# A change to a kernel

A Trainium2 kernel in raw Bass. Each change is traced through the code before it is run; then its result is given, and at the end why.

## The inputs

From the reference program:

~~~python
kernel_name = 'mk_recurrent_d2_jaxref_r8_415e50'
~~~

The reference program's inputs, by name, type and shape:

~~~text
L0_attn_x: float32 [8, 512, 128]
L0_attn_Wg: float32 [128, 128]
L0_attn_bg: float32 [128]
L0_attn_Wv: float32 [128, 128]
L0_attn_bv: float32 [128]
L0_attn_Wd: float32 [128, 128]
L0_attn_bd: float32 [128]
L0_ffn_macro_w: float32 [128, 4]
L0_ffn_micro_w: float32 [4, 128, 2]
L0_ffn_gate_w: float32 [8, 128, 256]
L0_ffn_up_w: float32 [8, 128, 256]
L0_ffn_down_w: float32 [8, 256, 128]
L1_attn_Wq: float32 [128, 128]
L1_attn_bq: float32 [128]
L1_attn_Wk: float32 [128, 128]
L1_attn_bk: float32 [128]
L1_attn_Wv: float32 [128, 128]
L1_attn_bv: float32 [128]
L1_attn_Wo: float32 [128, 128]
L1_attn_bo: float32 [128]
L1_ffn_gate_w: float32 [8, 128]
L1_ffn_w1: float32 [8, 128, 128]
L1_ffn_w2: float32 [8, 128, 128]
L1_ffn_w3: float32 [8, 128, 128]
L1_ffn_w1s: float32 [1, 128, 128]
L1_ffn_w2s: float32 [1, 128, 128]
L1_ffn_w3s: float32 [1, 128, 128]
~~~

## The kernel

This version passes the check below. Parts that the changes do not touch are left out, as marked.

~~~python
import math
from contextlib import ExitStack
import concourse.bass as bass
from concourse import mybir
ALU = mybir.AluOpType
ACT = mybir.ActivationFunctionType
AX_X = mybir.AxisListType.X
F32 = mybir.dt.float32
I32 = mybir.dt.int32
U32 = mybir.dt.uint32
F32R = mybir.dt.float32r
P = 128
SEQS = 8
TPS = 4
SEQ = TPS * P
TILES = SEQS * TPS
PARTS = 2
PSEQ = (3, 5)
PT = tuple(n * TPS for n in PSEQ)
P0 = (0, PT[0])
GROUPS = 4
EPG = 2
F0 = 256
FULL = PT[0] - GROUPS + 1
FT = TILES + GROUPS - 1
SORTED = FT
ROWS_AT = FULL
Y_FIRST = PT[0] + GROUPS
Y_TILES = (0, Y_FIRST, SORTED)
ZEROED = SORTED + SORTED % 2
STEPS = 11
ROW = P + EPG + 1
HC = EPG * F0 // P
E1 = 8
TOPK1 = 2
PAIRS = E1 // 2
W13 = 2 * E1 * P
W13S = W13 + 2 * P
UNITS = E1 + 1
SLOTS = 2 * UNITS
# ... lines 41 to 55 stand in the diff
SCORES_AT = (0, 0, 2, 2)
MASKED_AT = (1, 1, 3, 3)
FIRST_SCORES_AT = (5, 5, 6, 6)
FIRST_MASKED_AT = (6, 6, 7, 7)
KEYS_AT, STATE_AT = 3, 6
FIRST_KEYS_AT, FIRST_STATE_AT = 6, 8
KEY_BANKS = (2,) + (SEQS - 1) * (5,)
# ... lines 63 to 73 stand in the diff
C_BEFORE = C_TILE + FT
CONSTS = C_BEFORE + E1 * E1
def gated_recurrent_moe_two_layers(
    nc, x, consts, router0, attn0_w, attn0_b, gate_up0, down0,
    attn1_w, attn1_b, wo1, bo1, w13, w2, out,
):
    ctx = ExitStack()
    with ctx:
        def sb(name, shape, dt=F32):
            return ctx.enter_context(nc.sbuf_tensor(name, shape, dt))
        def sem(name):
            return ctx.enter_context(nc.semaphore(name))
        sorted_rows = nc.dram_tensor("sorted_rows", [ZEROED * P, ROW], F32, kind="Internal").ap()
        home_y = nc.dram_tensor("home_y", [(TILES + SORTED) * P + 1, P], F32, kind="Internal").ap()
# ... lines 88 to 90 left out
        y_t = home_y[1:TILES * P + 1].rearrange("(b t p) d -> b p t d", p=P, t=TPS)
        score_rows = nc.dram_tensor("score_rows", [2, TPS * E1, P], F32, kind="Internal").ap()
        ps = ctx.enter_context(nc.psum_tensor("ps", [P, 8, 512], F32))
        cst = sb("cst", [P, CONSTS])
        ident = cst[:, C_ID:C_ID + P]
        lower = cst[:, C_LOWER:C_LOWER + P]
        ones = cst[:, C_ONES:C_ONES + P]
        fall = cst[:, C_FALL:C_FALL + E1]
        r0 = sb("r0", [P, NR])
        a0w = sb("a0w", [P, 3 * P])
        a0b = sb("a0b", [P, 3])
        a0bh = sb("a0bh", [P, 3])
# ... lines 103 to 109 left out
        vg_w = sb("vg_w", [P, P + E1])
        bv_wo = sb("bv_wo", [P, P])
        bv_cols = sb("bv_cols", [P, P])
        minus_half = sb("minus_half", [P, TPS])
        zero_rows = sb("zero_rows", [P, 2 * ROW])
        warm = sb("warm", [P, 1])
        xa = sb("xa", [P, TILES, P])
        xnT = sb("xnT", [P, SEQS * SEQ])
        sorted_sb = sb("sorted_sb", [P, ROWS_AT + TILES, ROW])
        rows = sorted_sb[:, ROWS_AT:ROWS_AT + TILES, :]
# ... lines 120 to 127 stand in the diff
        st = sb("st", [P, TILES, 6])
        mv = sb("mv", [P, TILES, 2])
        var = sb("var", [P, TILES])
        rstd = sb("rstd", [P, TILES])
        most = max(PT)
        nmr = sb("nmr", [P, TILES])
        half = sb("half", [P, 1])
# ... lines 135 to 144 left out
        base = sb("base", [P, GROUPS])
        limit = sb("limit", [P, GROUPS])
        jump = sb("jump", [P, GROUPS])
        left = sb("left", [P, GROUPS])
        mixed = sb("mixed", [P, GROUPS])
        steps = sb("steps", [P, STEPS])
        step_by = sb("step_by", [1, STEPS])
        where = sb("where", [P, GROUPS, most])
# ... lines 153 to 159 stand in the diff
        tv = sb("tv", [P, 2, SEQ])
        sx_round = sb("sx_round", [P, 2, P], F32R)
        sx_rest = sb("sx_rest", [P, 2, P], F32R)
        dummy = sb("first_act", [P, 2])
        gy = sb("gy", [P, SEQ])
        st1 = sb("st1", [P, TPS, 6])
        mv1 = sb("mv1", [P, TPS, 2])
# ... lines 167 to 170 left out
        xn1T = sb("xn1T", [P, SEQ])
        exp_qk, relu_qk = tg, tv
        qT = sb("qT", [P, SEQ])
        kT = sb("kT", [P, SEQ])
# ... lines 175 to 188 left out
        gf = sb("gf", [P, SEQ])
        xc0_round = sb("xc0_round", [P, SEQ], F32R)
        xc0_rest = sb("xc0_rest", [P, SEQ], F32R)
# ... lines 192 to 204 left out
        at, w0_round = in_one_place(
            [[("at", [P, TPS, SEQ], F32)]], [("w0_round", [P, GROUPS * 2 * GU0], F32R)])
        w13_raw, w13_rest = in_one_place([[("w13_raw", [P, W13S], F32)]], [("w13_rest", [P, W13S], F32R)])
        sg0, xc1_round, xc1_rest = in_one_place(
            [[("sg0", [P, 2, 512], F32)]], [("xc1_round", [P, SEQ], F32R), ("xc1_rest", [P, SEQ], F32R)])
        xc_round, xc_rest = (xc0_round, xc1_round), (xc0_rest, xc1_rest)
        td, scan, w13_round, of = in_one_place(
            [[("td", [P, 2, SEQ], F32), ("scan", [P, 2, SEQ], F32)]],
            [("w13_round", [P, W13S], F32R), ("of", [P, SEQ], F32)])
        h0, h0T, gu = in_one_place(
            [[("h0", [P, 2, 512], F32), ("h0T", [P, 2, 512], F32)]], [("gu", [P, RING, 2, SEQ], F32)])
        HALF_E = E1 // 2 * SEQ
        spread = ((sorted_sb[:, 0:Y_FIRST, :].rearrange("p n c -> p (n c)")[:, 0:HALF_E], w0_raw[:, 0:HALF_E]),
                  (w0_raw[:, HALF_E:2 * HALF_E], w0d[:, 0:HALF_E]))
        names = """dummy_set warm ident_in consts_in attn0_in attn1_in experts0_in down0_in experts1_in zeroed zero_tile pool_const
# ... lines 220 to 232 stand in the diff
        o_stored = sem("o_stored")
        def wait(eng, name, value):
            if not (isinstance(value, int) and value <= 0):
                eng.wait_ge(s[name] if isinstance(name, str) else name, value)
        scattered = [sem(f"scattered{h}") for h in range(PARTS)]
        def part_of(q):
# ... lines 239 to 250 left out
        def _(sp):
            def load_x(q):
                sp.dma_start(xa[:, TPS * q:TPS * (q + 1), :], x_t[q]).then_inc(x_in[q], 16)
            load_x(0)
            load_x(1)
            sp.dma_start(ident, consts[:, C_ID:C_ID + P]).then_inc(s["ident_in"], 16)
            sp.dma_start(r0[:, :], router0).then_inc(s["ident_in"], 16)
            load_x(2)
            load_x(3)
            sp.dma_start(cst[:, C_LOWER:CONSTS], consts[:, C_LOWER:CONSTS]).then_inc(s["consts_in"], 16)
            load_x(4)
            sp.dma_start(a0w[:, :], attn0_w).then_inc(s["attn0_in"], 16)
            sp.dma_start(a0b[:, :], attn0_b).then_inc(s["attn0_in"], 16)
# ... lines 264 to 266 left out
            sp.wait_ge(s["zero_tile"], 1)
            sp.dma_start(sorted_rows.rearrange("(p n r) c -> p n (r c)", p=P, r=2),
                         zero_rows[:, :].unsqueeze(1).broadcast_to([P, ZEROED // 2, 2 * ROW])).then_inc(s["zeroed"], 16)
            for to, src in ((a1w, attn1_w), (a1b, attn1_b), (wo, wo1), (bo, bo1)):
                sp.dma_start(to[:, :], src).then_inc(s["attn1_in"], 16)
            sp.dma_start(w0_raw[:, :], gate_up0).then_inc(s["experts0_in"], 16)
            sp.dma_start(w0d[:, :], down0).then_inc(s["down0_in"], 16)
# ... lines 274 to 281 stand in the diff
                    sp.wait_ge(y_home[h], 16 * (Y_TILES[h + 1] - Y_TILES[h]))
                sp.dma_start(seq_of(ya, b), y_t[b]).then_inc(gathered[b], 16)
            def store_scores(k):
                sp.wait_ge(s["c_scoreT_out"], k + 1)
                sp.dma_start(score_rows[k % 2], scoreT[:, :]).then_inc(s["score_stored"], 16)
                sp.wait_ge(s["score_stored"], 16 * (k + 1))
            def spread_scores(k, half):
                rows_of = score_rows[k % 2].rearrange("r p -> (r p)")[half * HALF_E:(half + 1) * HALF_E]
                sp.dma_start(spread[k % 2][half], rows_of.unsqueeze(0).broadcast_to([P, HALF_E])).then_inc(spread_in[half], 16)
            def store_out(j, part=slice(0, TPS)):
                sp.dma_start(out_t[j][:, part, :], xa[:, TPS * j + part.start:TPS * j + part.stop, :]).then_inc(o_stored, 16)
# ... lines 293 to 296 left out
            sp.wait_ge(s["f_down"], SORTED)
            spread_scores(0, 1)
            load_y(PSEQ[0])
            for j in range(SEQS):
                if j > 0:
                    sp.wait_ge(s["m_xo"], j)
                    store_out(j - 1)
                if j + 1 < SEQS:
                    store_scores(j + 1)
                    if j > 0:
                        sp.wait_ge(s["m_free"], SLOTS * j)
# ... lines 308 to 312 left out
            for i in range(2):
                sp.wait_ge(s["m_xo"], SEQS + i)
                store_out(SEQS - 1, slice(2 * i, 2 * i + 2))
            sp.wait_ge(o_stored, 16 * (SEQS + 1))
        @block.gpsimd
        def _(pool):
            pool.memset(minus_half[:, :], -0.5).then_inc(s["pool_const"], 1)
            pool.memset(zero_rows[:, :], 0.0).then_inc(s["zero_tile"], 1)
            pool.memset(vo[:, :, :, P:P + 1], 1.0).then_inc(s["pool_const"], 1)
            pool.memset(half[:, :], 0.5).then_inc(s["pool_const"], 1)
# ... lines 323 to 334 stand in the diff
                for q in range(PSEQ[0]) if h == 0 else (SEQS - 1,):
                    normed_by(pool, q)
                for t in range(P0[h], P0[h] + PT[h]):
                    pool.indirect_dma_start(
                        sorted_rows, bass.IndirectOffsetOnAxis(ap=slot[:, t:t + 1], axis=0),
                        rows[:, t, :], None).then_inc(scattered[h], 16)
            scatter(0)
            scatter(1)
            def bring_home(n):
                pool.wait_ge(s["homes"], 1 if n < FULL else PARTS)
                pool.wait_ge(s["f_y"], n + 1)
# ... lines 346 to 348 left out
            def split_w13(i):
                p, rest = divmod(i, 2)
                c = slice(4 * P * p, min(4 * P * (p + 1), W13S))
# ... lines 352 to 383 left out
            pool.wait_ge(s["rec_scan"], SEQS)
            pool.wait_ge(s["experts1_in"], 16 * 3)
            for n in range(SORTED):
                if n == T_GY[0] + 1:
                    scales(0)
                if n == T_TURN - 1:
                    rest_of(0)
                if n == T_GY[1] + 4:
                    scales(1)
                bring_home(n)
                if SPLIT_AT <= n < SPLIT_AT + 2 * (PAIRS + 1):
                    split_w13(n - SPLIT_AT)
# ... lines 396 to 421 left out
        def _(act):
            act.wait_ge(s["dummy_set"], 1)
            nc.scalar.activation(dummy[:, 1:2], dummy[:, 0:1], ACT.Silu).then_inc(s["warm"], 1)
            def normalise(q):
                act.wait_ge(s["rstds"], q + 1)
                for t in range(TPS * q, TPS * (q + 1)):
                    last = nc.scalar.activation(rows[:, t, 0:P], xa[:, t, :], ACT.Identity, bias=nmr[:, t:t + 1],
                                                scale=rstd[:, t:t + 1])
                last.then_inc(s["normed_act"], 1)
            def xnT_out(q):
                act.wait_ge(s["turned"], q + 1)
                nc.scalar.copy(xnT[:, q * SEQ:(q + 1) * SEQ], ps[:, XN_BANKS[q], :]).then_inc(s["xnT_ready"], 1)
            def router_tanh(h):
                act.wait_ge(s["routed"], sum(PSEQ[:h + 1]))
                wait(act, "counted", h)
                nc.scalar.activation(th_r[:, 0:PT[h], :], ps[:, 7, 0:PT[h] * NR].rearrange("p (t r) -> p t r", r=NR),
                                     ACT.Tanh, scale=0.5).then_inc(s["scored"], 1)
            def rec_tanh(q):
                par = q % 2
                act.wait_ge(s["rec_mm"], q + 1)
                wait(act, "rec_scan", q - 1)
                nc.scalar.activation(td[:, par, :], ps[:, 3 * par + 2, :], ACT.Tanh, bias=a0bh[:, 2:3],
                                     scale=0.5).then_inc(s["rec_keep"], 1)
                nc.scalar.activation(tg[:, par, :], ps[:, 3 * par, :], ACT.Tanh, bias=a0bh[:, 0:1], scale=0.5)
                nc.scalar.activation(tv[:, par, :], ps[:, 3 * par + 1, :], ACT.Tanh,
                                     bias=a0b[:, 1:2]).then_inc(s["rec_act"], 1)
# ... lines 448 to 453 stand in the diff
            def round_w0(g):
                c = slice(2 * GU0 * g, 2 * GU0 * (g + 1))
                nc.scalar.copy(w0_round[:, c], w0_raw[:, c]).then_inc(s["w0_rounded"], 1)
            act.wait_ge(s["pool_const"], 5)
            normalise(0)
            xnT_out(0)
# ... lines 460 to 471 left out
            rec_tanh(0)
# ... lines 473 to 476 left out
            round_w0(0)
            rec_tanh(1)
            round_w0(1)
            rec_tanh(2)
            rec_out(0)
            round_w0(2)
# ... lines 483 to 491 stand in the diff
            def gate_silu(n, par):
                act.wait_ge(s["f_gate"], n + 1)
                wait(act, "f_h", n - 1)
                nc.scalar.activation(sg0[:, par, :], ps[:, par, :], ACT.Silu).then_inc(s["f_sg"], 1)
            def h0T_late(n):
                act.wait_ge(s["f_hT"], n + 1)
                nc.scalar.copy(h0T[:, n % 2, :], ps[:, 4, :]).then_inc(s["f_hTs"], 1)
            def result_late(n):
                act.wait_ge(s["f_down"], n + 1)
                bank = LAST_DOWN_BANK if n == SORTED - 1 else 6
                nc.scalar.copy(sorted_sb[:, n, 0:P], ps[:, bank, 0:P]).then_inc(s["f_y"], 1)
            def late_slot(n):
                gate_silu(n, n % 2)
                if n + 1 < SORTED:
# ... lines 506 to 514 left out
            def normalised(k):
                act.wait_ge(s["c_rstd"], 2 * (k + 1))
                wait(act, "c_turned", k)
                for t in range(TPS):
                    last = nc.scalar.activation(xn1[:, t, :], xa[:, TPS * k + t, :], ACT.Identity, bias=nmr1[:, t:t + 1],
                                                scale=rstd1[:, t:t + 1])
# ... lines 521 to 530 left out
            def relu(k, i, bank):
                act.wait_ge(s[("c_q", "c_k")[i]], k + 1)
                wait(act, "c_qkT", 2 * k)
                nc.scalar.activation(relu_qk[:, i, :], ps[:, bank, :], ACT.Relu, bias=a1b[:, i:i + 1])
                nc.scalar.activation(exp_qk[:, i, :], ps[:, bank, :], ACT.Relu, bias=a1bn[:, i:i + 1],
                                     scale=-1.0).then_inc(s["c_relu"], 1)
# ... lines 537 to 539 left out
            def feature_exp(k):
                act.wait_ge(s["c_relu"], 2 * (k + 1))
                nc.scalar.activation(exp_qk[:, :, :], exp_qk[:, :, :], ACT.Exp, scale=-1.0).then_inc(s["c_expq"], 1)
# ... lines 543 to 557 left out
                    wait(act, "m_h", E1 * (j - 1) + 6)
                    nc.scalar.activation(gu[:, 0, 0, :], ps[:, BANKS[0], :], ACT.Silu).then_inc(s["m_sg"], 1)
                else:
                    act.wait_ge(s["m_free"], SLOTS * j + 2 * e + 1)
                    nc.scalar.activation(gu[:, e % RING, 0, :], gu[:, e % RING, 0, :], ACT.Silu).then_inc(s["m_sg"], 1)
            def final_silu(j):
                act.wait_ge(s["m_y"], UNITS * (j + 1))
# ... lines 565 to 577 stand in the diff
                    gy_silu(0)
                if n == T_GY[1]:
                    gy_silu(1)
                if n == T_TURN - 1:
                    normalised(0)
                if n == T_TURN:
                    xn1T_out(0, 5)
                    round_of(0)
                if n == T_TURN + 3:
                    softmax_exp(0)
                if n == T_TURN + 4:
                    relu(0, 0, 5)
                if n == T_TURN + 5:
                    relu(0, 1, 5)
                if n == T_TURN + 6:
                    normalised(1)
                if n == T_TURN + 7:
                    scoreT_out(0, 5)
            h0T_late(SORTED - 1)
            xn1T_out(1, 2)
            result_late(SORTED - 2)
            result_late(SORTED - 1)
            act.wait_ge(s["f_h"], SORTED)
# ... lines 601 to 645 left out
            for i in range(2):
                c = slice(i * 2 * P, (i + 1) * 2 * P)
                nc.scalar.activation(gf[:, c], ps[:, 3, c], ACT.Silu).then_inc(s["m_gf"], 1)
        @block.tensor
        def _(pe):
            pe.wait_ge(s["zero_tile"], 1)
            def turn_xn(q):
# ... lines 653 to 655 left out
                for t in range(TPS):
                    last = pe.transpose(ps[:, XN_BANKS[q], t * P:(t + 1) * P], rows[:, TPS * q + t, 0:P], ident)
                last.then_inc(s["turned"], 1)
            def route(q):
# ... lines 660 to 662 left out
                for t in range(TPS * q, TPS * (q + 1)):
                    c = (t - P0[h]) * NR
                    last = pe.matmul(ps[:, 7, c:c + NR], xnT[:, t * P:(t + 1) * P], r0[:, :], start=True, stop=True)
                last.then_inc(s["routed"], 1)
            def place(h):
# ... lines 668 to 670 left out
                pe.wait_ge(s["scored"], h + 1)
                pe.matmul(ps[:, PLACE_BANKS[h], 0:GROUPS], lower, cum[:, :, PT[h] - 1], start=True, stop=True)
                pe.matmul(ps[:, PLACE_BANKS[h], GROUPS:2 * GROUPS], ones, cum[:, :, PT[h] - 1], start=True, stop=True).then_inc(s["placed"], 1)
            def rec_project(q):
                par = q % 2
                wait(pe, "rec_act", q - 1)
                for i in (2, 0, 1):
# ... lines 678 to 683 stand in the diff
                for t in range(TPS):
                    last = pe.transpose(ps[:, REC_BANKS[q], t * P:(t + 1) * P], scan[:, q % 2, t * P:(t + 1) * P], ident)
                last.then_inc(s["rec_turned"], 1)
            def fuse_weights():
                pe.wait_ge(s["attn1_in"], 16 * 4)
                pe.wait_ge(s["bias1_ready"], 1)
                pe.wait_ge(s["tot_out"], PARTS)
                pe.matmul(ps[:, 7, 0:P], a1w[:, 2 * P:3 * P], wo[:, :], start=True, stop=True)
                pe.matmul(ps[:, 7, P:2 * P], bv_cols[:, :], wo[:, :], start=True, stop=True).then_inc(s["fused"], 1)
# ... lines 693 to 702 left out
            rec_project(0)
# ... lines 704 to 709 left out
            turn_xn(6)
            route(5)
            turn_xn(7)
            route(6)
            route(7)
            pe.wait_ge(s["tot_out"], 1)
            rec_project(1)
# ... lines 717 to 727 stand in the diff
                return pe.snap(reg, min_val=0, max_val=(GROUPS - 1) * D0)
            def in_parts(bank, par, c):
                pe.matmul(bank, sx_round[:, par, :], w0_round[:, c], start=True, stop=False)
                pe.matmul(bank, sx_rest[:, par, :], w0_round[:, c], start=False, stop=False)
                return pe.matmul(bank, sx_round[:, par, :], w0_rest[:, c], start=False, stop=True)
            def gate(n, par):
                g = group_of(at_hand[par])
                pe.wait_ge(s["f_xr"], n + 1)
                in_parts(ps[:, par, :], par, bass.ds(g * (2 * GU0 // D0), GU0)).then_inc(s["f_gate"], 1)
            def up(n, par):
                g = group_of(at_hand[par])
                in_parts(ps[:, 2 + par, :], par, bass.ds(g * (2 * GU0 // D0) + GU0, GU0)).then_inc(s["f_up"], 1)
            def down(n, par):
                g = group_of(behind[par])
                pe.wait_ge(s["f_hTs"], n + 1)
                bank = LAST_DOWN_BANK if n == SORTED - 1 else 6
                if bank == 6:
                    wait(pe, "f_y", n)
# ... lines 746 to 748 left out
                last.then_inc(s["f_down"], 1)
            def turn_rows_late(n):
                pe.transpose(ps[:, 7, 0:P], sorted_sb[:, n, 0:P], ident).then_inc(s["f_turned"], 1)
            def turn_h0_late(n):
                pe.wait_ge(s["f_h"], n + 1)
                for c in range(HC):
                    last = pe.transpose(ps[:, 4, c * P:(c + 1) * P], h0[:, n % 2, c * P:(c + 1) * P], ident)
                last.then_inc(s["f_hT"], 1)
            def late_slot(n):
                par = n % 2
                gate(n, par)
                if n + 1 < SORTED:
                    turn_rows_late(n + 1)
                up(n, par)
                if n + 1 < SORTED:
# ... lines 764 to 774 left out
            def values(k, pair, bank):
                pe.wait_ge(s["c_xT"], k + 1)
                for t in (2 * pair, 2 * pair + 1):
                    o = (t % 2) * (P + E1)
                    last = pe.matmul(ps[:, bank, o:o + P + E1], xn1T[:, t * P:(t + 1) * P], vg_w[:, :], start=True, stop=True)
# ... lines 780 to 807 left out
            def attend(j):
# ... lines 809 to 812 left out
                for c in range(TPS):
                    o = (c % CHUNK) * (P + 1)
                    to, first = ps[:, (2, 5)[c // CHUNK], o:o + P + 1], c // CHUNK * CHUNK
                    if first > 0:
                        pe.matmul(to, qT[:, c * P:(c + 1) * P], state[:, :], start=True, stop=False)
                    for sr in range(first, c + 1):
# ... lines 819 to 821 left out
            def gate_up(j, u):
# ... lines 823 to 827 left out
                c = slice(c, c + P)
# ... lines 829 to 843 left out
            def turn_result(j, part=slice(0, TPS), bank=4):
                for t in range(part.start, part.stop):
                    last = pe.transpose(ps[:, bank, t * P:(t + 1) * P], gf[:, t * P:(t + 1) * P], ident)
                last.then_inc(s["m_gfT"], 1)
            pe.wait_ge(s["group_ready"], 1)
            pe.reg_load(at_hand[0], group[0:1, 0:1])
# ... lines 850 to 879 stand in the diff
                    pe.wait_ge(s["c_round"], 1)
                    values(0, 0, 5)
                if n == T_TURN + 2:
                    pe.wait_ge(s["c_lg"], 1)
                    values(0, 1, 5)
                if n == T_TURN + 3:
                    pe.wait_ge(s["c_lg"], 2)
                    query(0, 5)
                if n == T_TURN + 5:
                    pe.wait_ge(s["c_relu"], 1)
                    key(0, 5)
                if n == T_TURN + 6:
# ... lines 892 to 894 left out
            for u in range(AHEAD - 1):
                pe.wait_ge(s["f_sg"], SORTED - (SORTED - 1 + u) % 2)
                gate_up(0, u)
            down(SORTED - 2, SORTED % 2)
            turn_h0_late(SORTED - 1)
            turn_xn1(1, 2)
            gate_up(0, AHEAD - 1)
            down(SORTED - 1, 1 - SORTED % 2)
            for j in range(SEQS):
                k = j + 1
                for u in range(SLOTS):
# ... lines 906 to 911 left out
                    if j == 0:
                        if u == 2:
                            values(1, 0, 5)
                            pe.wait_ge(s["f_y"], SORTED)
# ... lines 916 to 962 left out
            for i in range(2):
                pe.wait_ge(s["m_gf"], SEQS + i)
                turn_result(SEQS - 1, slice(2 * i, 2 * i + 2), (4, 6)[i])
        @block.vector
        def _(dve):
            chain = [0]
            def link(ins):
                chain[0] += 1
                ins.then_inc(s["chain"], 1)
                dve.wait_ge(s["chain"], chain[0])
            nc.vector.memset(dummy[:, :], 0.0).then_inc(s["dummy_set"], 1)
            def stats(q):
                tiles = range(TPS * q, TPS * (q + 1))
                dve.wait_ge(x_in[q], 16)
                for t in tiles:
                    last = nc.vector.bn_stats(st[:, t, :], xa[:, t, :])
                link(last)
                for t in tiles:
                    last = nc.vector.bn_aggr(mv[:, t, :], st[:, t, :])
                link(last)
# ... lines 983 to 998 stand in the diff
            def groups(h):
                n = PT[h]
                to_groups = [P, n, GROUPS]
                sc, oh, macro = sc_r[:, 0:n, :], ohg[:, 0:n, :], sc_r[:, 0:n, 0:GROUPS]
                dve.wait_ge(s["scored"], h + 1)
                link(nc.vector.tensor_scalar(sc, th_r[:, 0:n, :], 0.5, 0.5, ALU.mult, ALU.add))
                link(nc.vector.tensor_reduce(best[:, 0:n], macro, AX_X, ALU.max))
                link(nc.vector.tensor_tensor(oh, macro, best[:, 0:n].unsqueeze(2).broadcast_to(to_groups), ALU.is_ge))
                link(nc.vector.tensor_tensor(oh, oh, fall[:, E1 - GROUPS:E1].unsqueeze(1).broadcast_to(to_groups), ALU.mult))
                link(nc.vector.tensor_reduce(best_e[:, 0:n], oh, AX_X, ALU.max))
# ... lines 1009 to 1012 left out
            def usable(h):
                n = PT[h]
                micro = sc_r[:, 0:n, GROUPS:NR].rearrange("p t (g e) -> p t g e", e=EPG)
# ... lines 1016 to 1022 left out
            def weights_of_groups(h):
                n = PT[h]
                micro = sc_r[:, 0:n, GROUPS:NR].rearrange("p t (g e) -> p t g e", e=EPG)
# ... lines 1026 to 1028 left out
                link(nc.vector.tensor_tensor(uw[:, 0:n, :, :], micro,
                                             us.unsqueeze(3).broadcast_to([P, n, GROUPS, EPG]), ALU.mult))
                nc.vector.tensor_reduce(rows[:, P0[h]:P0[h] + n, P:P + EPG], uw[:, 0:n, :, :].rearrange("p t g e -> p t e g"),
                                        AX_X, ALU.add)
# ... lines 1033 to 1036 left out
            group_no = cst[:, C_TILE:C_TILE + GROUPS]
            before, total = tot[:, 0:GROUPS], tot[:, GROUPS:2 * GROUPS]
            full_tiles = ends[:, GROUPS - 1:GROUPS]
            def full_bases():
                link(nc.vector.tensor_scalar(ntile[:, :], total, 1.0 / P, (P / 2 - 0.5) / P, ALU.mult, ALU.subtract))
                link(nc.vector.tensor_scalar(ntile[:, :], ntile[:, :], MAGIC, MAGIC, ALU.add, ALU.subtract))
                link(nc.vector.tensor_tensor_scan(ends[:, :], ones[:, 0:GROUPS], ntile[:, :], 0.0, ALU.mult, ALU.add))
                nc.vector.tensor_scalar(limit[:, :], ends[:, :], float(P), None, ALU.mult)
                nc.vector.tensor_tensor(jump[:, :], group_no, ends[:, :], ALU.subtract)
                link(nc.vector.tensor_tensor(base[:, :], ends[:, :], ntile[:, :], ALU.subtract))
                nc.vector.tensor_scalar(jump[:, :], jump[:, :], full_tiles, float(P), ALU.add, ALU.mult)
                link(nc.vector.scalar_tensor_tensor(base[:, :], base[:, :], float(P), before, ALU.mult, ALU.add))
                link(nc.vector.tensor_scalar(base[:, :], base[:, :], 1.0, None, ALU.subtract))
            def left_over():
                link(nc.vector.scalar_tensor_tensor(left[:, :], ntile[:, :], -float(P), total, ALU.mult, ALU.add))
                nc.vector.tensor_scalar(limit[:, :], group_no, full_tiles, float(P), ALU.add, ALU.mult)
                nc.vector.tensor_copy(steps[:, 0:GROUPS], ends[:, :])
                link(nc.vector.tensor_scalar(steps[:, GROUPS:2 * GROUPS], group_no, full_tiles, 1.0, ALU.add, ALU.add))
                link(nc.vector.tensor_tensor(mixed[:, :], limit[:, :], left[:, :], ALU.add))
                link(nc.vector.tensor_scalar(limit[:, :], limit[:, :], float(P), None, ALU.add))
            def last_bases():
                link(nc.vector.tensor_tensor(ntile[:, :], total, left[:, :], ALU.add))
                link(nc.vector.tensor_scalar(ntile[:, :], ntile[:, :], 1.0 / P, (P / 2 + 0.5) / P, ALU.mult, ALU.subtract))
                link(nc.vector.tensor_scalar(ntile[:, :], ntile[:, :], MAGIC, MAGIC, ALU.add, ALU.subtract))
# ... lines 1061 to 1063 left out
                link(nc.vector.tensor_tensor(base[:, :], mixed[:, :], before, ALU.add))
                nc.vector.tensor_tensor(jump[:, :], jump[:, :], group_no, ALU.subtract)
                link(nc.vector.tensor_scalar(base[:, :], base[:, :], 1.0, None, ALU.subtract))
                link(nc.vector.tensor_scalar(jump[:, :], jump[:, :], GROUPS - 1.0, float(P), ALU.add, ALU.mult))
                nc.vector.tensor_scalar(steps[:, 2 * GROUPS:STEPS], ends[:, 0:GROUPS - 1], steps[:, 2 * GROUPS - 1:2 * GROUPS],
                                        None, ALU.add)
            def slots(h):
                n = PT[h]
                to = [P, GROUPS, n]
                w, b = where[:, :, 0:n], beyond[:, :, 0:n]
                link(nc.vector.tensor_tensor(w, cum[:, :, 0:n], base[:, :].unsqueeze(2).broadcast_to(to), ALU.add))
# ... lines 1075 to 1078 left out
                link(nc.vector.tensor_reduce(slot_f[:, 0:n], w.rearrange("p g t -> p t g"), AX_X, ALU.add))
                nc.vector.tensor_copy(slot[:, P0[h]:P0[h] + n], slot_f[:, 0:n]).then_inc(s["slots_ready"], 1)
            def groups_of_tiles(first, stop, bounds, weights):
                n = stop - first
                to = [1, n, bounds.shape[1]]
                p = past[0:1, 0:n, 0:bounds.shape[1]]
                link(nc.vector.tensor_tensor(p, cst[0:1, C_TILE + first:C_TILE + stop].unsqueeze(2).broadcast_to(to),
                                             bounds.unsqueeze(1).broadcast_to(to), ALU.is_ge))
                link(nc.vector.tensor_tensor(p, p, weights.unsqueeze(1).broadcast_to(to), ALU.mult))
                link(nc.vector.tensor_reduce(group_f[:, 0:n], p, AX_X, ALU.add))
                nc.vector.tensor_copy(group[:, first:stop], group_f[:, 0:n]).then_inc(s["group_ready"], 1)
            def rec_value(q):
                par = q % 2
                dve.wait_ge(s["rec_act"], q + 1)
                nc.vector.scalar_tensor_tensor(tg[:, par, :], tg[:, par, :], 1.0, tv[:, par, :],
                                               ALU.add, ALU.mult).then_inc(s["rec_x"], 1)
            def rec_scan(q):
                par = q % 2
                dve.wait_ge(s["rec_x"], q + 1)
                dve.wait_ge(s["rec_keep"], 2 * q + 2)
                wait(dve, "rec_turned", q - 1)
                nc.vector.tensor_tensor_scan(scan[:, par, :], td[:, par, :], tg[:, par, :], 0.0,
                                             ALU.mult, ALU.add).then_inc(s["rec_scan"], 1)
            def rest_of_w0(g):
                dve.wait_ge(s["w0_rounded"], g + 1)
                c = slice(2 * GU0 * g, 2 * GU0 * (g + 1))
                nc.vector.tensor_tensor(w0_rest[:, c], w0_raw[:, c], w0_round[:, c].bitcast(F32),
                                        ALU.subtract).then_inc(s["w0_split"], 1)
            def normalise(q):
                dve.wait_ge(s["rstds"], q + 1)
                for t in range(TPS * q, TPS * (q + 1)):
                    last = nc.vector.tensor_scalar(rows[:, t, 0:P], xa[:, t, :], rstd[:, t:t + 1], nmr[:, t:t + 1],
# ... lines 1111 to 1116 left out
            normalise(2)
            dve.wait_ge(s["attn0_in"], 32)
            nc.vector.tensor_scalar(a0bh[:, :], a0b[:, :], 0.5, None, ALU.mult).then_inc(s["bias0_ready"], 1)
            stats(3)
            stats(4)
            stats(5)
            stats(6)
# ... lines 1124 to 1130 stand in the diff
            weights_of_groups(0)
            slots(0)
            dve.wait_ge(s["pool_const"], 5)
            groups_of_tiles(0, FULL, ends[0:1, 0:GROUPS - 1], step_by[:, 0:GROUPS - 1])
            left_over()
            dve.wait_ge(s["attn1_in"], 16 * 4)
            nc.vector.tensor_scalar(a1bn[:, :], a1b[:, 0:2], -1.0, None, ALU.mult)
            nc.vector.tensor_scalar(bv_cols[:, :], ones, a1b[:, 2:3], None, ALU.mult).then_inc(s["bias1_ready"], 1)
            rec_value(0)
            rec_scan(0)
            groups(1)
            usable(1)
            weights_of_groups(1)
            rec_value(1)
            rec_scan(1)
# ... lines 1146 to 1161 stand in the diff
                                        ALU.subtract).then_inc(s["f_xr"], 1)
            def hidden_late(n):
                par = n % 2
                dve.wait_ge(s["f_sg"], n + 1)
                wait(dve, "f_hT", n - 1)
                dve.wait_ge(s["f_up"], n + 1)
                for e in range(EPG):
                    c = slice(e * F0, (e + 1) * F0)
                    last = nc.vector.scalar_tensor_tensor(h0[:, par, c], sg0[:, par, c], sorted_sb[:, n, P + e:P + e + 1],
                                                          ps[:, 2 + par, c], ALU.mult, ALU.mult)
                last.then_inc(s["f_h"], 1)
            def late_slot(n):
                par = n % 2
                if n + 1 < SORTED:
# ... lines 1176 to 1194 left out
            def values_out(k, pair, bank):
# ... lines 1196 to 1199 left out
                nc.vector.tensor_tensor(vo[:, k % 2, 2 * pair:2 * pair + 2, 0:P], two[:, :, 0:P],
                                        bv_wo[:, :].unsqueeze(1).broadcast_to([P, 2, P]), ALU.add)
                nc.vector.tensor_copy(lg[:, 2 * pair:2 * pair + 2, :], two[:, :, P:P + E1]).then_inc(s["c_lg"], 1)
            def below_max(k):
                dve.wait_ge(s["c_lg"], 2 * (k + 1))
                link(nc.vector.tensor_reduce(rm[:, :], lg[:, :, :], AX_X, ALU.max))
                nc.vector.tensor_tensor(lg[:, :, :], lg[:, :, :], rm[:, :].unsqueeze(2).broadcast_to([P, TPS, E1]),
                                        ALU.subtract).then_inc(s["c_lgm"], 1)
            def ranks(k):
# ... lines 1209 to 1213 left out
                before = cst[:, C_BEFORE:CONSTS].unsqueeze(1).broadcast_to([P, TPS, E1 * E1])
                link(nc.vector.tensor_tensor(flat, flat, before, ALU.is_gt))
                link(nc.vector.tensor_reduce(rank[:, :, :], ahead[:, :, :, :], AX_X, ALU.add))
            def scored(k):
                dve.wait_ge(s["c_exp"], k + 1)
                link(nc.vector.tensor_reduce(rs[:, :], e1[:, :, :], AX_X, ALU.add))
# ... lines 1220 to 1222 left out
                wait(dve, "c_scoreT", k)
                nc.vector.scalar_tensor_tensor(score[:, :, :].rearrange("p e t -> p t e"), rank[:, :, :], float(TOPK1),
                                               pr[:, :, :], ALU.is_lt, ALU.mult).then_inc(s["c_scores"], 1)
            dve.wait_ge(sorted_in[0], 16)
            rest_of_rows(0, 0)
            homes_of(0, FULL)
            for n in range(SORTED):
# ... lines 1230 to 1242 stand in the diff
                        added(k)
                    if n == T_GY[k] + 1 + 3 * k:
                        stats1(k)
                    if n == T_GY[k] + 2 + 3 * k:
                        variances(k)
                if n == T_TURN + 1:
                    values_out(0, 0, 5)
                if n == T_TURN + 2:
                    values_out(0, 1, 5)
                    below_max(0)
                if n == T_TURN + 3:
                    ranks(0)
                if n == T_TURN + 5:
                    scored(0)
            def masked(j, sr):
# ... lines 1258 to 1261 left out
                nc.vector.tensor_tensor(at[:, sr, sr * P:sr * P + w], ps[:, SCORE_BANKS[sr], o:o + w],
                                        cst[:, C_CAUSAL:C_CAUSAL + w], ALU.mult).then_inc(s["c_at"], 1)
# ... lines 1264 to 1271 left out
            def attended(j, half):
                for c in (2 * half, 2 * half + 1):
# ... lines 1274 to 1276 left out
                if half:
# ... lines 1278 to 1283 left out
            def scaled(j, u):
# ... lines 1285 to 1292 left out
                c = (e - 1) % (E1 // 2) * SEQ
                nc.vector.tensor_tensor(gu[:, e % RING, part, :], ps[:, BANKS[u % RING], :],
                                        spread[j % 2][(e - 1) // (E1 // 2)][:, c:c + SEQ], ALU.mult).then_inc(s["m_free"], 1)
            def final(j, i=None):
                c = slice(0, SEQ) if i is None else slice(2 * P * i, 2 * P * (i + 1))
# ... lines 1298 to 1346 left out
            for i in range(2):
                link(final(SEQS - 1, i))
                c = slice(2 * P * i, 2 * P * (i + 1))
# ... lines 1350 to 1352 left out
def kernel(**inputs):
# ... lines 1354 to 1365 left out
    consts[:, C_TILE:C_TILE + FT] = np.arange(FT)
# ... lines 1367 to 1369 left out
    ge = lambda w: w.reshape(GROUPS, EPG, P, F0).transpose(2, 0, 1, 3).reshape(P, GROUPS, EPG * F0)
# ... lines 1371 to 1402 left out
~~~

## The check

Each version is built for the chip and then run in the instruction-level simulator with its race detector on. The run must end, and the outputs must be finite and agree with the reference within bounds. A version can fail by a data race, a semaphore race, a deadlock, NaN or inf, wrong values, a read of memory that it has not written, or a refusal by the build. The simulator fills memory that was never written with NaN and refuses most reads of bytes that still belong to an earlier tile. The race detector takes semaphore waits and drains, with what follows from them, as order. Queue order serves between TensorE's matmuls and transposes, except in the row-tile case below; on another engine it does not order a compute instruction's write after an earlier compute instruction's read, whatever the distance. It also counts as data races, when nothing orders them, two engines on one PSUM bank and 32-partition quadrant, reads included; two matmuls from different row tiles of one tiling mode into one bank and quadrant; and two Pool instructions in which different Q7 cores both read or both write the same 16 partitions, the cores being counted from each operand's start partition. A wait on an engine's compute instruction covers its earlier compute instructions. Most reads of SBUF or PSUM bytes last written under another tensor's name are refused, padding included.

## Change 1, to the kernel above

~~~diff
--- before.py
+++ after.py
@@ -41,15 +41,17 @@
 GU0 = EPG * F0
 D0 = HC * P
 NR = GROUPS + GROUPS * EPG
-T_GY = (20, 24)
-T_TURN = 24
+T_GY = (23, 27)
+T_TURN = 27
 XN_BANKS = (6, 5, 4, 6, 5, 6, 5, 6)
 PLACE_BANKS = (3, 7)
 ON_DVE = (1, 2)
-LATE = 2
-TURN_AFTER = (2, 4)
+LATE = 4
+EARLY = SEQS - LATE
+VISITS = 4
 WARM = 8
-REC_BANKS = (SEQS - LATE) * (6,) + LATE * (5,)
+REC_BANKS = EARLY * (6,) + LATE * (5,)
+SOON = FULL + 3
 BANKS = (0, 1, 7)
 CHUNK = TPS // 2
 SCORE_BANKS = (6, 6, 4, 4)
@@ -63,11 +65,11 @@
 RING = 3
 AHEAD = 3
 LAST_DOWN_BANK = 3
-SPLIT_AT = 2
+SPLIT_AT = VISITS * LATE + 2
 LN_EPS = 1e-5
 TOPK_EPS = 1e-9
 ATT_EPS = 1e-6
-MAGIC = float(1 << 23)
+MAGIC = float(3 << 22)
 C_ID, C_LOWER, C_CAUSAL, C_ONES = (i * P for i in range(4))
 C_FALL = C_CAUSAL + SEQ
 C_TILE = C_FALL + E1
@@ -120,8 +122,9 @@
         slot = sb("slot", [P, TILES], U32)
         home = sb("home", [P, SORTED], U32)
         home_f = sb("home_f", [P, SORTED])
+        token_no = sb("token_no", [P, SORTED])
         away = sb("away", [P, SORTED])
-        place_no = sb("place_no", [P, 1])
+        token_i = sb("token_i", [P, SORTED], I32)
         group = sb("group", [1, SORTED], I32)
         sT = sb("sT", [P, TILES, P])
         ya = xnT[:, :].rearrange("p (t d) -> p t d", d=P)
@@ -153,7 +156,7 @@
         beyond = sb("beyond", [P, GROUPS, most])
         slot_f = sb("slot_f", [P, most])
         group_f = sb("group_f", [1, SORTED])
-        past = sb("past", [P, SORTED, STEPS])
+        past = sb("past", [1, SORTED, STEPS])
         usum = sb("usum", [P, most, GROUPS])
         uw = sb("uw", [P, most, GROUPS, EPG])
         tg = sb("tg", [P, 2, SEQ])
@@ -220,13 +223,13 @@
             chain vars rstd_at rstds normed_act normed_dve turned xnT_ready routed scored
             counted placed tot_out slots_ready group_ready bias0_ready bias1_ready
             rec_mm rec_act rec_keep rec_x rec_scan rec_turned rec_out fused fused_out
-            w0_rounded w0_split f_turned f_xT f_xr f_gate f_up f_sg f_h f_hT f_hTs f_down f_y
+            numbered late_mm rec_gate w0_rounded w0_split f_turned f_xT f_xr f_gate f_up f_sg f_h f_hT f_hTs f_down f_y
             c_gy c_var c_rstd c_xn c_turned c_xT c_round c_rest w13_split c_q c_k c_relu c_expq c_qkT
             c_v c_lg c_lgm c_exp c_scores c_scoreT c_scoreT_out c_a c_at c_keys c_keys_out c_state c_state_out c_num c_s1
             homes m_gu m_free m_sg m_h m_y m_gf m_gfT m_of m_xo score_stored""".split()
         s = {n: sem(n) for n in names}
         x_in = [sem(f"x_in{q}") for q in range(SEQS)]
-        sorted_in = [sem(f"sorted_in{h}") for h in range(PARTS)]
+        sorted_in = [sem(f"sorted_in{h}") for h in range(PARTS + 1)]
         y_home = [sem(f"y_home{h}") for h in range(PARTS)]
         spread_in = [sem(f"spread_in{i}") for i in range(2)]
         gathered = [sem(f"gathered{q}") for q in range(SEQS)]
@@ -274,8 +277,9 @@
             sp.dma_start(vg_w[:, P:P + E1], w13[:, W13S:]).then_inc(s["experts1_in"], 16)
             sp.dma_start(w13_raw[:, :], w13[:, 0:W13S]).then_inc(s["experts1_in"], 16)
             sp.dma_start(w2s[:, :], w2).then_inc(s["experts1_in"], 16)
-            for h, n in enumerate((slice(0, FULL), slice(FULL, SORTED))):
-                sp.wait_ge(scattered[h], 16 * PT[h])
+            for h, n in enumerate((slice(0, FULL), slice(FULL, SOON), slice(SOON, SORTED))):
+                if h < PARTS:
+                    sp.wait_ge(scattered[h], 16 * PT[h])
                 sp.dma_start(sorted_sb[:, n, :], rows_t[:, n, :]).then_inc(sorted_in[h], 16)
             def load_y(b):
                 for h in range(part_of(b) + 1):
@@ -323,12 +327,18 @@
             pool.memset(step_by[:, :], float(D0)).then_inc(s["pool_const"], 1)
             pool.wait_ge(s["pool_const"], 4)
             pool.memset(step_by[:, GROUPS - 1:2 * GROUPS:GROUPS], float(D0 * (1 - GROUPS))).then_inc(s["pool_const"], 1)
+            pool.iota(token_i[:, :], pattern=[[P, SORTED]], base=1, channel_multiplier=1).then_inc(s["numbered"], 1)
+            pool.wait_ge(s["numbered"], 1)
+            pool.tensor_copy(token_no[:, :], token_i[:, :]).then_inc(s["numbered"], 1)
+            pool.wait_ge(s["numbered"], 2)
+            pool.tensor_copy(rows[:, :, P + EPG], token_no[:, 0:TILES]).then_inc(s["numbered"], 1)
             for q in range(SEQS):
                 pool.wait_ge(s["vars"], q + 1)
                 part = slice(q * TPS, (q + 1) * TPS)
                 pool.tensor_tensor(rstd[:, part], var[:, part], minus_half[:, :], ALU.pow).then_inc(s["rstd_at"], 1)
                 pool.wait_ge(s["rstd_at"], q + 1)
                 pool.tensor_tensor(nmr[:, part], nmr[:, part], rstd[:, part], ALU.mult).then_inc(s["rstds"], 1)
+            pool.wait_ge(s["numbered"], 3)
             pool.wait_ge(s["zeroed"], 16)
             def scatter(h):
                 pool.wait_ge(s["slots_ready"], h + 1)
@@ -448,6 +458,21 @@
                 act.wait_ge(s["rec_keep"], 2 * q + 1)
                 nc.scalar.activation(td[:, par, :], td[:, par, :], ACT.Identity, bias=half[:, 0:1],
                                      scale=0.499).then_inc(s["rec_keep"], 1)
+            def late_tanh(q, i):
+                par = q % 2
+                act.wait_ge(s["late_mm"], 3 * (q - EARLY) + i + 1)
+                if i == 0:
+                    act.wait_ge(s["rec_scan"], q - 1)
+                    nc.scalar.activation(td[:, par, :], ps[:, 5, :], ACT.Tanh, bias=a0bh[:, 2:3],
+                                         scale=0.5).then_inc(s["rec_keep"], 1)
+                    act.wait_ge(s["rec_keep"], 2 * q + 1)
+                    nc.scalar.activation(td[:, par, :], td[:, par, :], ACT.Identity, bias=half[:, 0:1],
+                                         scale=0.499).then_inc(s["rec_keep"], 1)
+                if i == 1:
+                    nc.scalar.activation(tg[:, par, :], ps[:, 5, :], ACT.Tanh, bias=a0bh[:, 0:1],
+                                         scale=0.5).then_inc(s["rec_gate"], 1)
+                if i == 2:
+                    nc.scalar.activation(tv[:, par, :], ps[:, 5, :], ACT.Tanh, bias=a0b[:, 1:2]).then_inc(s["rec_act"], 1)
             def rec_out(q):
                 act.wait_ge(s["rec_turned"], q + 1)
                 nc.scalar.copy(seq_of(sT, q), ps[:, REC_BANKS[q], :].rearrange("p (t d) -> p t d", d=P)).then_inc(s["rec_out"], 1)
@@ -483,9 +508,11 @@
             rec_tanh(3)
             rec_out(1)
             round_w0(3)
-            for q in range(4, SEQS - 1):
+            for q in range(4, EARLY):
                 rec_tanh(q)
                 rec_out(q - 2)
+            for q in range(max(2, EARLY - 2), EARLY):
+                rec_out(q)
             def sxT_out(n, par):
                 act.wait_ge(s["f_turned"], n + 1)
                 nc.scalar.copy(sx_round[:, par, :], ps[:, 7, 0:P]).then_inc(s["f_xT"], 1)
@@ -565,13 +592,14 @@
                 wait(act, "m_gfT", j)
                 nc.scalar.activation(gf[:, :], ps[:, 3, :], ACT.Silu).then_inc(s["m_gf"], 1)
             sxT_out(0, 0)
-            rec_tanh(SEQS - 1)
-            rec_out(SEQS - LATE - 1)
             for n in range(SORTED):
                 late_slot(n)
-                for i in range(LATE):
-                    if n == TURN_AFTER[i]:
-                        rec_out(SEQS - LATE + i)
+                if n < VISITS * LATE:
+                    q, i = EARLY + n // VISITS, n % VISITS
+                    if i < 3:
+                        late_tanh(q, i)
+                    else:
+                        rec_out(q)
                 if n == T_GY[0]:
                     act.wait_ge(s["bias1_ready"], 1)
                 if n == T_GY[0]:
@@ -678,6 +706,17 @@
                     last = pe.matmul(ps[:, 3 * par + i, :], a0w[:, i * P:(i + 1) * P],
                                      xnT[:, q * SEQ:(q + 1) * SEQ], start=True, stop=True)
                 last.then_inc(s["rec_mm"], 1)
+            def late_project(q, i):
+                if i == 0:
+                    pe.wait_ge(s["rec_act"], EARLY)
+                    pe.wait_ge(s["rec_out"], q)
+                if i == 1:
+                    pe.wait_ge(s["rec_keep"], 2 * q + 1)
+                if i == 2:
+                    pe.wait_ge(s["rec_gate"], q - EARLY + 1)
+                c = (2, 0, 1)[i]
+                pe.matmul(ps[:, 5, :], a0w[:, c * P:(c + 1) * P],
+                          xnT[:, q * SEQ:(q + 1) * SEQ], start=True, stop=True).then_inc(s["late_mm"], 1)
             def rec_turn(q):
                 pe.wait_ge(s["rec_scan"], q + 1)
                 wait(pe, "rec_out", q)
@@ -717,11 +756,12 @@
             place(1)
             rec_project(2)
             rec_turn(0)
-            for q in range(3, SEQS - 1):
+            for q in range(3, EARLY):
                 rec_project(q)
                 rec_turn(q - 2)
                 if q == 3:
                     fuse_weights()
+            rec_turn(EARLY - 2)
             at_hand = [pe.alloc_register(f"at_hand{par}") for par in range(2)]
             behind = [pe.alloc_register(f"behind{par}") for par in range(2)]
             def group_of(reg):
@@ -850,30 +890,34 @@
             pe.wait_ge(s["fused_out"], 1)
             pe.wait_ge(sorted_in[0], 16)
             turn_rows_late(0)
-            rec_project(SEQS - 1)
-            pe.wait_ge(s["rec_act"], SEQS - 1)
+            pe.wait_ge(s["rec_act"], EARLY)
             pe.wait_ge(s["w0_split"], GROUPS)
             gate(0, 0)
             up(0, 0)
-            rec_turn(SEQS - LATE - 1)
+            rec_turn(EARLY - 1)
             pe.reg_mov(behind[0], at_hand[0])
             pe.reg_load(at_hand[1], group[0:1, 1:2])
             pe.wait_ge(s["f_xr"], 1)
             turn_rows_late(1)
+            late_project(EARLY, 0)
             for n in range(1, SORTED):
                 if n == FULL - 1:
                     pe.wait_ge(s["group_ready"], PARTS)
                     pe.wait_ge(sorted_in[1], 16)
+                if n == SOON - 1:
+                    pe.wait_ge(sorted_in[2], 16)
                 if n == T_TURN:
                     pe.wait_ge(s["experts1_in"], 16 * 3)
                 if n == 1:
                     pe.wait_ge(s["down0_in"], 16)
-                    pe.wait_ge(s["rec_act"], SEQS)
-                    pe.wait_ge(s["rec_out"], SEQS - LATE)
+                    pe.wait_ge(s["rec_out"], EARLY)
                 late_slot(n)
-                for i in range(LATE):
-                    if n == TURN_AFTER[i]:
-                        rec_turn(SEQS - LATE + i)
+                if n < VISITS * LATE:
+                    q, i = EARLY + n // VISITS, n % VISITS
+                    if i < 3:
+                        late_project(q, i)
+                    else:
+                        rec_turn(q)
                 if n == T_TURN:
                     turn_xn1(0, 5)
                 if n == T_TURN + 1:
@@ -983,16 +1027,10 @@
                 nc.vector.tensor_scalar(nmr[:, tiles.start:tiles.stop], mv[:, tiles.start:tiles.stop, 0], -1.0, None, ALU.mult)
                 nc.vector.tensor_scalar(var[:, tiles.start:tiles.stop], mv[:, tiles.start:tiles.stop, 1], LN_EPS, None,
                                         ALU.add).then_inc(s["vars"], 1)
-            def homes():
-                link(nc.vector.tensor_reduce(place_no[:, :], lower, AX_X, ALU.add))
-                link(nc.vector.tensor_scalar(place_no[:, :], place_no[:, :], -1.0, float(P), ALU.mult, ALU.add))
-                link(nc.vector.tensor_scalar(home_f[:, :], cst[:, C_TILE:C_TILE + SORTED], float(P), place_no[:, :],
-                                             ALU.mult, ALU.add))
-                nc.vector.tensor_copy(rows[:, :, P + EPG], home_f[:, 0:TILES])
-                nc.vector.tensor_scalar(away[:, :], home_f[:, :], float(TILES * P), None, ALU.add)
             def homes_of(first, stop):
                 came = sorted_sb[:, first:stop, P + EPG]
                 to = home_f[:, first:stop]
+                link(nc.vector.tensor_scalar(away[:, first:stop], token_no[:, first:stop], float(TILES * P), None, ALU.add))
                 link(nc.vector.scalar_tensor_tensor(to, came, 0.0, away[:, first:stop], ALU.is_equal, ALU.mult))
                 link(nc.vector.tensor_tensor(to, to, came, ALU.add))
                 nc.vector.tensor_copy(home[:, first:stop], to).then_inc(s["homes"], 1)
@@ -1124,7 +1162,6 @@
             dve.wait_ge(s["consts_in"], 16)
             groups(0)
             stats(7)
-            homes()
             usable(0)
             counts(0)
             full_bases()
@@ -1146,16 +1183,19 @@
             counts(1)
             last_bases()
             slots(1)
-            groups_of_tiles(FULL, SORTED, steps[0:1, :], step_by[:, :])
-            for q in range(2, SEQS - LATE):
+            rest_of_w0(0)
+            rest_of_w0(1)
+            rec_value(2)
+            rec_scan(2)
+            rest_of_w0(2)
+            dve.wait_ge(s["fused"], 1)
+            nc.vector.tensor_copy(vg_w[:, 0:P], ps[:, 7, 0:P])
+            nc.vector.tensor_copy(bv_wo[:, :], ps[:, 7, P:2 * P]).then_inc(s["fused_out"], 1)
+            rest_of_w0(3)
+            for q in range(3, EARLY):
                 rec_value(q)
                 rec_scan(q)
-                if q - 2 < GROUPS:
-                    rest_of_w0(q - 2)
-                if q == 3:
-                    dve.wait_ge(s["fused"], 1)
-                    nc.vector.tensor_copy(vg_w[:, 0:P], ps[:, 7, 0:P])
-                    nc.vector.tensor_copy(bv_wo[:, :], ps[:, 7, P:2 * P]).then_inc(s["fused_out"], 1)
+            groups_of_tiles(FULL, SORTED, steps[0:1, :], step_by[:, :])
             def rest_of_rows(n, par):
                 dve.wait_ge(s["f_xT"], n + 1)
                 nc.vector.tensor_tensor(sx_rest[:, par, :], ps[:, 7, 0:P], sx_round[:, par, :].bitcast(F32),
@@ -1230,13 +1270,12 @@
                 if n == FULL:
                     dve.wait_ge(sorted_in[1], 16)
                 late_slot(n)
-                if n == FULL:
+                if n == SOON:
+                    dve.wait_ge(sorted_in[2], 16)
                     homes_of(FULL, SORTED)
-                for i in range(LATE):
-                    if n == 2 * i:
-                        rec_value(SEQS - LATE + i)
-                    if n == 2 * i + 1:
-                        rec_scan(SEQS - LATE + i)
+                if n < VISITS * LATE and n % VISITS == 2:
+                    rec_value(EARLY + n // VISITS)
+                    rec_scan(EARLY + n // VISITS)
                 for k in range(2):
                     if n == T_GY[k] + 1:
                         gated(k)
~~~

### Trace

1. The diff, in order.
- Constants: T_GY (23, 27), T_TURN 27, LATE 4, EARLY 4, VISITS 4, REC_BANKS four 6s and four 5s, SOON 12 (FULL 9, SORTED 35), SPLIT_AT 18, MAGIC 3<<22.
- Buffers: `token_no` and `token_i` added, `place_no` removed, `past` now one partition.
- Semaphores: `numbered`, `late_mm`, `rec_gate`, and a third `sorted_in`.
- SP: the sorted load is cut in three at 9 and 12.
- Pool: iota, cast and a copy into `rows[:, :, P + EPG]`, then a wait on `numbered` 3.
- ACT: `late_tanh`; the early loop shrinks and a tail of `rec_out` follows; the calls after `sxT_out(0, 0)` are removed; visits for n < 16.
- PE: `late_project` into bank 5; `rec_turn` calls regrouped; waits moved.
- DVE: `homes` removed, `homes_of` uses `token_no`, `rest_of_w0` and the fused copies are reordered, late value/scan at n % 4 == 2.

2. Token numbers. The iota gives 1 + p + 128t in int32, and `tensor_copy` casts it to F32; each step waits on `numbered` 1, then 2, and the copy to `rows` makes 3. `pool.wait_ge(s["numbered"], 3)` precedes both scatters. The normalise writes touch `rows[:, t, 0:P]` only, so the columns are disjoint. Does DVE read `token_no` without a wait on Pool? `homes_of(0, FULL)` comes after `dve.wait_ge(sorted_in[0], 16)`, whose DMA waits on `scattered[0]`, issued by Pool after `numbered` 3. That chain orders the read.

3. `past` on one partition: every printed use is `past[0:1, ...]`. Growth is 2 × 140 bytes less 4 per partition, too little to sum.

4. MAGIC at 1.5·2^23: adding and subtracting it rounds small values to integers, negative ones included. The values here are at most 35, so the rounding holds.

5. Third load: `sorted_in[2]` has no scatter wait of its own, but SP has already waited for `scattered[1]` at h = 1. PE waits for it at n = 11 (SOON − 1), ahead of `turn_rows_late(12)`. DVE waits at n = 12 before `homes_of(FULL, SORTED)`. Covered.

6. Bank 5 in the late visits. For q = 4, i = 0, PE waits `rec_act` 4, so ACT has finished reading banks 3 to 5 of `rec_tanh(3)`. For i = 1 it waits `rec_keep` 9, the first increment for q = 4, which follows the tanh read of bank 5. For i = 2 it waits `rec_gate` 1. `rec_turn(4)` waits `rec_scan` 5, which follows `rec_x`, which follows `rec_act` 5, so the third tanh has read the bank. For q = 5, `rec_out` 5 frees it. The last visit, n = 15, is `rec_turn(7)`; the first other use printed is at T_TURN = 27. No conflict in bank 5.

7. `td`, `tg` and `tv` by parity: `act.wait_ge(s["rec_scan"], q - 1)` at i = 0 covers `rec_scan(q-2)` and the `rec_value(q-2)` before it on DVE. Those buffers are safe.

8. `scan` and `w13_round` share bytes. The split starts at n = 18, after `bring_home(18)` waits `f_y` 19, and PE's `rec_turn(7)` at n = 15 precedes the matmul behind that `f_y`. Pool's `rec_scan` wait of 8 before its loop is met at DVE n = 14. The inside of `split_w13` is left out, but the order needed comes from these printed waits.

9. The transition on ACT. The early sequence as printed is: `rec_tanh(0)`, `round_w0(0)`, `rec_tanh(1)`, `round_w0(1)`, `rec_tanh(2)`, `rec_out(0)`, `round_w0(2)`, `rec_tanh(3)`, `rec_out(1)`, `round_w0(3)`. The loop `for q in range(4, EARLY)` is `range(4, 4)`, empty. Then `for q in range(max(2, EARLY - 2), EARLY): rec_out(q)` issues `rec_out(2)` and `rec_out(3)`. Only later comes `sxT_out(0, 0)`. `rec_out(q)` begins `act.wait_ge(s["rec_turned"], q + 1)`, so ACT needs `rec_turned` = 3, then 4, before `sxT_out(0, 0)`.

10. Who gives `rec_turned` 4? On PE: `rec_turn(0)` after `rec_project(2)`; the loop `range(3, 4)` gives `rec_project(3)`, `rec_turn(1)`, `fuse_weights()`; then `rec_turn(EARLY - 2)`, which is `rec_turn(2)`. The count stands at 3. Is this reachable? `rec_turn(2)` waits `rec_scan` 3 and `rec_out` 2. DVE reaches `rec_scan(2)` before its `fused` wait, and ACT does `rec_out(1)` before its tail. Then `rec_out(2)` passes on count 3, and ACT stops at `rec_out(3)` needing 4.

11. The fourth turn on PE is `rec_turn(EARLY - 1)`, standing after `gate(0, 0)` and `up(0, 0)`. `gate` contains `pe.wait_ge(s["f_xr"], n + 1)`, here 1. Can `f_xr` reach 1 otherwise? Its increment is in DVE's `rest_of_rows`, first called as `rest_of_rows(0, 0)`, which starts `dve.wait_ge(s["f_xT"], n + 1)`. The `f_xT` increment is in `sxT_out`, whose first call, `sxT_out(0, 0)`, stands behind `rec_out(3)` on ACT.

12. The ring: ACT `rec_out(3)` waits for PE `rec_turn(3)`; PE is held in `gate(0, 0)` for DVE `rest_of_rows(0, 0)`; DVE is held for ACT `sxT_out(0, 0)`. A wait holds its own engine's stream, and the Trainium skill states that ScalarE's queue is strict FIFO, so `sxT_out` cannot pass `rec_out(3)`. Could some left-out line turn sequence 3 early? The text between `fuse_weights` and `gate(0, 0)` is printed apart from definitions, and an extra `rec_turn` would break the count that `rec_out(q)`'s own wait assumes. The old order had the same gap closed differently: the turn after `gate` was of sequence 5, and `rec_out(SEQS - LATE - 1)` stood after `sxT_out(0, 0)`. The change deleted that later call and put its counterpart, `rec_out(3)`, ahead of it.

13. Remaining places, briefly. DVE's reordering: `fused` needs `rec_turn(1)`, which needs `rec_scan` 2, already issued, so that wait is met. `rec_scan(3)` needs `rec_turned` 2, also met. The later gy and turn visits keep their offsets, with the last at 34 = SORTED − 1.

14. Weighing. No printed access before the stop is unordered, and no new operand looks illegal. The cycle of steps 9 to 12 involves no timing, so it occurs on every schedule, before the first late tile. The forecast is that the run stops with ACT, PE and DVE waiting on one another.

Verdict before the run: it deadlocks (chance of passing: 3 in 100).

### Result

The version deadlocked.

~~~text
DeadlockException: Deadlock detected!
simulate(): machine quiescent with 15 timeline(s) still parked — deadlock:
  Core 0: ACT waits for PE, PE waits for DVE, DVE waits for ACT.
  Core 0: ACT is stuck at I-933 (TensorCopy, kernel.py:478): rec_turned (Sem134) is 3 and must be >= 4. PE I-1943 (Matmult, kernel.py:724) would add 1, but comes 14 instructions after I-7064, where PE is stuck; 4 more instructions wou
~~~

## Trying a fix

Steps 9 to 12 found it: ACT's I-933 is the copy of `rec_out(3)`, with `rec_turned` at 3 of 4; PE's I-1943 belongs to `rec_turn(3)`, behind the stop at I-7064, `gate(0, 0)`'s wait. The message is cut after "4 more instructions wou".

~~~diff
--- before.py
+++ after.py
@@ -512,5 +512,5 @@
                 rec_tanh(q)
                 rec_out(q - 2)
-            for q in range(max(2, EARLY - 2), EARLY):
+            for q in range(max(2, EARLY - 2), EARLY - 1):
                 rec_out(q)
             def sxT_out(n, par):
@@ -593,4 +593,5 @@
                 nc.scalar.activation(gf[:, :], ps[:, 3, :], ACT.Silu).then_inc(s["m_gf"], 1)
             sxT_out(0, 0)
+            rec_out(EARLY - 1)
             for n in range(SORTED):
                 late_slot(n)
~~~

ACT now gives `f_xT` 1 first, so DVE gives `f_xr` 1, PE passes `gate(0, 0)` and `rec_turn(3)` lifts `rec_turned` to 4. That turn needs `rec_out` 3, still given earlier; `late_project(4, 0)` needs 4, given before ACT's late loop. No count or buffer changes. The remaining risk is a second fault in the late visits, or in left-out code, that the stop hid; the printed late waits close no other ring. Chance of passing: 84 in 100.

The patched version passed the check.

The run confirms that the ring is gone and that no second fault hid behind it in the check; the patched version was not run on a chip. The patch cures the fault: both turns stay, and only `rec_out(EARLY - 1)` moves after `sxT_out(0, 0)`. It adds no wait and gives up no part of the change. Moving PE's `rec_turn(EARLY - 1)` ahead of `gate(0, 0)` looks like another place to mend, but no run tested it.

## Why change 1 failed

The deciding rule comes from the code and the message: a wait holds its engine's later instructions, so it must not stand ahead of an instruction on which its own producer depends. Before the change `rec_out(SEQS - LATE - 1)` stood after `sxT_out(0, 0)`, which kept the order safe.

A chip would hang too: the Trainium skill's page on debugging hangs names unsatisfiable semaphore waits as a cause.

The trace in hindsight. The verdict was right, and steps 9 to 12 decided it. Step 12 sets aside an extra turn in left-out lines by inference, and step 8 rests partly on the unprinted body of `split_w13`, though the printed `f_y` wait carries it. Steps 2 to 8 and 13 found no other fault, and the pass of the patched version, which differs only in the place of `rec_out(3)`, agrees with them as far as the check goes.

To carry over. When a software pipeline's prologue is shortened or its calls are moved, recount each consumer's semaphore value against the producer calls that precede the next cross-engine wait, and check that no consumer stands ahead of an instruction that its producer needs.
